# A change to a kernel

A Trainium2 kernel in Tile for eight cores. Each change is traced through the code before it is run; then its result is given, and at the end why.

## The inputs

From the reference program:

~~~python
kernel_name = 'mk_conv_seq_d1_conv_nhwc64_cd6556'
_drawn_inputs = setup_float32
def setup_float32(seed: int = 0):
    np.random.seed(seed)
    _w = jnp.asarray
    def _rec_inputs():
        import jax
        import jax.numpy as jnp
        _gk = jax.random.key(0)
        x = -7.109e-05 + 0.9999 * jax.random.normal(jax.random.fold_in(_gk, 1), (16, 256, 256, 64), jnp.float32)
        return x
    x = _rec_inputs()
    def _L0_conv_setup():
        import jax, jax.numpy as jnp
        import numpy as np
        B, H, W, C = (16, 256, 256, 64)
        M1, M2 = (20, 20)
        key = jax.random.key(0)
        k1, k2, k3, k4 = jax.random.split(key, 4)
        std = 5.0 / 3.0 * np.sqrt(2.0 / (C + C))
        points = jax.random.normal(k1, (B, H, W, C), dtype=jnp.float32)
        kernel_real = std * jax.random.normal(k2, (M1, M2, C, C), dtype=jnp.float32)
        kernel_imag = std * jax.random.normal(k3, (M1, M2, C, C), dtype=jnp.float32)
        w_lin = jax.random.normal(k4, (C, C), dtype=jnp.float32) / np.sqrt(C)
        return {'points': points, 'kernel_real': kernel_real, 'kernel_imag': kernel_imag, 'w_lin': w_lin}
    _L0_conv_all = _L0_conv_setup()
    _L0_conv_in = {k: v for k, v in _L0_conv_all.items() if k in ('kernel_real', 'kernel_imag', 'w_lin', )}
    del _L0_conv_all
    return {
        "x": x,
        "L0_conv_kernel_real": _L0_conv_in["kernel_real"],
        "L0_conv_kernel_imag": _L0_conv_in["kernel_imag"],
        "L0_conv_w_lin": _L0_conv_in["w_lin"],
    }
def setup_float32(seed=0):
    import zlib
    import numpy as np
    out = dict(_drawn_inputs(seed))
    spreads = {}
    factors = {}
    for name, (base, spread) in spreads.items():
        noise = np.random.default_rng([zlib.crc32(name.encode()), seed]).standard_normal(out[name].shape)
        drawn = base * np.exp(spread * noise) if base else spread * noise
        out[name] = jnp.asarray(drawn.astype(out[name].dtype))
    for name, factor in factors.items():
        out[name] = (out[name] * factor).astype(out[name].dtype)
    return out
def setup_inputs():
    return {k: jnp.asarray(v).astype(jnp.bfloat16) for k, v in setup_float32(0).items()}
~~~

## The kernel

This version passes the check below.

~~~python
import numpy as np
import ml_dtypes
from contextlib import ExitStack
from itertools import chain
from concourse import mybir
import concourse.bass as bass
from concourse.libnrt import logical_to_physical_core_id, get_dma_mask_from_physical
GROUP = [list(range(8))]
NARM = 256
SIZES = [2] * 8
START = [sum(SIZES[:i]) for i in range(len(SIZES))]
NG = len(SIZES)
LOCAL_X = 5
PW = 8
NBUF = 8
OUTSTANDING = 2
NST = 4
NPC = 32 // PW
def input_shard_spec():
    return {"x": (None, None, ("core_a", "core_b"), None)}
def _tables():
    bf = ml_dtypes.bfloat16
    h = np.arange(256)
    slots = np.array([(5 * r) // 2 + k for r in range(8) for k in range(3)])
    ang = 2 * np.pi * np.outer(h, slots - 10) / 256
    eh = np.stack([np.cos(ang), np.sin(ang)], 1) / 256.0
    eh = eh.reshape(2, 128, 48).transpose(1, 0, 2)
    ky = np.arange(20)
    beta = np.where(ky == 0, 1.0, 2.0)
    wf = np.zeros((8, 4, 32, 4, 2, 2, 20))
    ei = np.zeros((8, 40, 2, 32))
    for r in range(8):
        w = 32 * r + np.arange(32)
        th = 2 * np.pi * np.outer(w, ky) / 256
        c, s = np.cos(th), np.sin(th)
        for q in range(4):
            wf[r, q, :, q, 0, 0], wf[r, q, :, q, 0, 1] = c, -s
            wf[r, q, :, q, 1, 0], wf[r, q, :, q, 1, 1] = -s, -c
        ei[r, 0:20, 0], ei[r, 20:40, 0] = (beta * c).T, (-beta * s).T
        ei[r, 0:20, 1], ei[r, 20:40, 1] = (beta * s).T, (beta * c).T
    wf = wf.reshape(8, 128, 320)
    ei = ei.reshape(8, 40, 64)
    hb = np.zeros((2, 2, 32, 2, 128))
    for r in range(8):
        for k in range(3):
            if r % 2 == 1 and k == 0:
                continue
            a = 2 * np.pi * h * ((5 * r) // 2 + k - 10) / 256
            hb[:, 0, 3 * r + k] = np.cos(a).reshape(2, 128) / 256.0
            hb[:, 1, 3 * r + k] = -np.sin(a).reshape(2, 128) / 256.0
    hb = hb.reshape(128, 256)
    eye = np.eye(128)
    ex = np.zeros((2, 2, 2, 16, 3, 64))
    for par in range(2):
        for lq in range(2):
            for ih in range(16):
                i = 4 * ih + 2 * lq + par
                ex[par, lq, 0, ih, 0, i] = 1
                ex[par, lq, 1, ih, 1, i] = 1
                ex[par, lq, 1, ih, 2, i] = -1
    misc = np.concatenate([eh.reshape(128, 96), eye, ex.reshape(128, 192), hb], 1)
    pad = np.zeros((8, 128, 64))
    pad[:, 0:40] = ei
    return np.concatenate([np.broadcast_to(misc, (8, 128, 672)), wf, pad], 2).astype(bf)
def _phys(base, r, arm):
    return logical_to_physical_core_id(base + r, arm.node_id_4, trn_type="TRN2")
def arm_rank(arm):
    return int(arm.logical) % 8
def route_to_rank0(arm):
    lg = int(arm.logical)
    dst = _phys(lg - lg % 8, 0, arm)
    return dst % 8, arm.pa.rid, get_dma_mask_from_physical(arm.pa.phys, dst)
def arrivals(arm, ranks):
    base = int(arm.logical) - arm_rank(arm)
    return sum(bin(get_dma_mask_from_physical(_phys(base, r, arm), arm.pa.phys)).count("1") for r in ranks)
def kernel(tc, ins, outs):
    nc = tc.nc
    bf, f32 = mybir.dt.bfloat16, mybir.dt.float32
    x, out = ins["x"], outs[0]
    pid = nc.sync.partition_id()
    tab_d = nc.inline_tensor(_tables(), name="tab")
    with ExitStack() as st:
        const = st.enter_context(tc.sbuf_pool(name="const", bufs=1))
        xp = st.enter_context(tc.sbuf_pool(name="xp", bufs=14))
        xfp = st.enter_context(tc.sbuf_pool(name="xfp", bufs=2))
        rp = st.enter_context(tc.sbuf_pool(name="rp", bufs=NBUF))
        xtp = st.enter_context(tc.sbuf_pool(name="xtp", bufs=4))
        wk = st.enter_context(tc.sbuf_pool(name="wk", bufs=2))
        one = st.enter_context(tc.sbuf_pool(name="one", bufs=1))
        ex2 = st.enter_context(tc.sbuf_pool(name="ex2", bufs=2))
        pst = st.enter_context(tc.psum_pool(name="pst", bufs=2))
        pso = st.enter_context(tc.psum_pool(name="pso", bufs=2))
        psm = st.enter_context(tc.psum_pool(name="psm", bufs=4))
        nev = [0]
        def evac(out_ap, in_ap):
            nev[0] += 1
            if nev[0] % 2:
                return nc.vector.tensor_copy(out_ap, in_ap)
            return nc.scalar.copy(out_ap, in_ap)
        def psum(name="ps"):
            return psm.tile([128, 512], f32, name="ps")
        def sized(pool, name, n):
            return pool.tile([40, 3072], bf, name=name)[:, 0:1536 * n]
        xts = {}
        def x_rows(b, hh, off):
            return x[b, hh * 128:(hh + 1) * 128, bass.ds(off, 32), :].rearrange("h w c -> h (w c)")
        def behind(late, first, sync=True):
            kind = mybir.DependencyClass.Sync if sync else mybir.DependencyClass.NoSync
            tc.add_manual_dep(late.ins, first.ins.name, mybir.DependencyInfo(kind, mybir.DependencyReason.DATA), reason="order")
        def load_local(b, q, p, late=None):
            for hh in range(2):
                t = xp.tile([128, 2048], bf, name="xin")
                d = q.dma_start(out=t[:], in_=x_rows(b, hh, (p % 2) * 32))
                if late is not None:
                    behind(d, late)
                xts[(b, hh)] = t
        pid_a = nc.scalar.partition_id()
        misc = const.tile([128, 1056], bf, name="misc")
        nc.sync.dma_start(out=misc[:], in_=tab_d[bass.ds(pid, 1), :, :].rearrange("o p f -> (o p) f"))
        for hh in range(2):
            xts[(0, hh)] = xp.tile([128, 2048], bf, name="xin")
        for wh in range(2):
            for hh, (q, p) in enumerate(((nc.sync, pid), (nc.scalar, pid_a))):
                q.dma_start(out=xts[(0, hh)][:, 1024 * wh:1024 * wh + 1024],
                            in_=x[0, hh * 128:(hh + 1) * 128, bass.ds((p % 2) * 32 + 16 * wh, 16), :].rearrange("h w c -> h (w c)"))
        eh = misc[:, 0:96].rearrange("p (a s) -> p a s", a=2)
        ident = misc[:, 96:224]
        ex = misc[:, 224:416].rearrange("p (a i) -> p a i", a=3)
        hb = misc[:, 416:672].rearrange("p (a h) -> p a h", a=2)
        wf = misc[:, 672:992].rearrange("p (a b c) -> p a b c", a=4, b=2)
        ei = misc[0:40, 992:1056].rearrange("p (a b) -> p a b", a=2)
        for hh, (q, p) in enumerate(((nc.sync, pid), (nc.scalar, pid_a))):
            xts[(1, hh)] = xp.tile([128, 2048], bf, name="xin")
            q.dma_start(out=xts[(1, hh)][:], in_=x_rows(1, hh, (p % 2) * 32))
        akt = rp.tile([128, 8, 64 * PW], bf, name="buf")
        ak = akt[:].rearrange("p r f -> p (r f)")[:, 0:3840].rearrange("p (m f) -> p m f", f=256)
        off = (pid * 5) // 2
        for ri, nm in enumerate(("L0_conv_kernel_real", "L0_conv_kernel_imag")):
            src = ins[nm][bass.ds(off, 3)].rearrange("x (yb mm) (ih il) j -> (mm ih) (x yb) (il j)", mm=4, il=4)
            nc.sync.dma_start(out=ak[64 * ri:64 * ri + 64], in_=src)
        wl = one.tile([64, 64], bf, name="wl")
        nc.sync.dma_start(out=wl[:], in_=ins["L0_conv_w_lin"][:, :])
        load_local(2, nc.sync, pid)
        load_local(3, nc.sync, pid)
        kt = const.tile([128, 15, 4, 4, 16], bf, name="kt")
        wb = const.tile([128, 128], bf, name="wb")
        def setup_weights():
            for m0 in range(0, 15, 4):
                n = min(4, 15 - m0)
                pt = pst.tile([128, 4, 2, 128], bf, name="pt")
                for m in range(n):
                    for lq in range(2):
                        behind(nc.tensor.transpose(pt[:, m, lq, :], ak[:, m0 + m, 128 * lq:128 * lq + 128], ident), marks["wdft"], False)
                for m in range(n):
                    evac(kt[:, m0 + m], pt[:, m].rearrange("p l (a mm ih) -> p mm (l a) ih", a=2, mm=4))
                yield
            nc.vector.memset(wb[:], 0.0)
            ps = psum()
            for u in range(2):
                nc.tensor.matmul(ps[64 * u:64 * u + 64, 0:64], lhsT=wl[:], rhs=ident[0:64, 0:64], start=True, stop=True)
            for u in range(2):
                s = slice(64 * u, 64 * u + 64)
                nc.vector.tensor_add(wb[s, s], ps[s, 0:64], ident[s, s])
            yield
        mxs = []
        for t in range(2):
            mx = const.tile([128, 2, 3, 2, 60], bf, name="mx%d" % t)
            nc.gpsimd.memset(mx[:], 0.0)
            mxs.append(mx)
        tf = const.tile([40, 128, 32], bf, name="tf")
        nc.gpsimd.memset(tf[:], 0.0)
        marks = {}
        xsb, ags, tprs, talls, vs = {}, {}, {}, {}, {}
        def fwd(gi, g):
            b = START[gi] + g
            n = SIZES[gi]
            xin = [xts[(b, hh)] for hh in range(2)]
            if g == 0:
                xsb[gi] = sized(one, "xsb", n).rearrange("p (r k g c) -> p r k g c", r=8, k=3, g=n)
            xg = xsb[gi]
            f = wk.tile([48, 64, 32], bf, name="f")
            for half in range(2):
                pss = [psum(), psum()]
                for hh in range(2):
                    for u in range(2):
                        w4 = 2 * half + u
                        m = nc.tensor.matmul(pss[u][0:48, :], lhsT=eh[:, hh, :], rhs=xin[hh][:, 512 * w4:512 * w4 + 512], start=(hh == 0), stop=(hh == 1))
                        if gi == 1 and g == 0 and half == 0 and hh == 0:
                            behind(m, marks["po"], False)
                for u in range(2):
                    w4 = 2 * half + u
                    evac(f[:, :, 8 * w4:8 * w4 + 8], pss[u][0:48, :].rearrange("p (w c) -> p c w", c=64))
                yield
            f1 = wk.tile([128, 16, 2, 24], bf, name="f1")
            pt = pst.tile([128, 16, 2, 24], bf, name="pt")
            for cp in range(16):
                nc.tensor.transpose(pt[:, cp].rearrange("p a s -> p (a s)"), f[:, 4 * cp:4 * cp + 4, :].rearrange("p c w -> p (c w)"), ident[0:48, 0:48])
            for q in range(2):
                evac(f1[:, 8 * q:8 * q + 8], pt[:, 8 * q:8 * q + 8])
            yield
            for q in range(4):
                ps = psum()
                for cs in range(2):
                    marks["wdft"] = nc.tensor.matmul(ps[0:40, 0:384], lhsT=wf[:, q, cs, :], rhs=f1[:, :, cs, :], start=(cs == 0), stop=(cs == 1))
                evac(xg[:, :, :, g, q::4].rearrange("p s k c -> p (s k) c"), ps[0:40, 0:384].rearrange("p (c s) -> p s c", s=24))
            yield
        def a2a(gi):
            n = SIZES[gi]
            ag = ags[gi] = sized(ex2, "ag", n).rearrange("p (r k g c) -> p r k g c", r=8, k=3, g=n)
            with tc.collective(replica_groups=GROUP, shared_outs=[ag], sems=1, stream="x") as cc:
                (recv,) = cc.sems
                inc = cc.remote_dma_broadcast_einops(
                    ag.rearrange("p r k g c -> p r (k g c)"), xsb[gi].rearrange("p r k g c -> p r (k g c)"),
                    remote_sem=recv, rearrange="R p S f -> S p R f")
                cc.wait_inc(recv, inc, acquire=[ag])
        def mix(gi, mark=None):
            n = SIZES[gi]
            ag = ags[gi]
            xc = wk.tile([128, n, 3, 2, 20], bf, name="xc%d" % n)
            ps = psum()
            i, tot = 0, n * 48
            for g in range(n):
                for k in range(3):
                    o = (g * 3 + k) * 40
                    for r in range(8):
                        for par in range(2):
                            nc.tensor.matmul(ps[64 * par:64 * par + 64, o:o + 40], lhsT=ag[:, r, k, g, :], rhs=ident[0:40, 0:40], start=(i < 2), stop=(i >= tot - 2))
                            i += 1
                yield
            marks[mark] = evac(xc[:].rearrange("p g k a y -> p (g k a y)"), ps[:, 0:120 * n])
            pm = psum()
            for k in range(3):
                for y in range(20):
                    m = 20 * k + y
                    for par in range(2):
                        s = slice(64 * par, 64 * par + 64)
                        nc.tensor.matmul(pm[s, 2 * n * m:2 * n * m + 2 * n], lhsT=kt[s, m // 4, m % 4].rearrange("p a ih -> p (a ih)"),
                                         rhs=xc[s, :, k, :, y], start=(m == 0), stop=(m == 59))
                yield
            mx = mxs[gi % 2]
            pv = pm[:, 0:120 * n].rearrange("p (k y g a) -> p a k g y", k=3, y=20, g=n)
            for ri in range(2):
                evac(mx[:, ri, :, 0:n, 20:40], pv[:, ri])
            yield
            pq = psum()
            i, tot = 0, 12 * n
            for k in range(3):
                for g in range(n):
                    o = (k * n + g) * 64
                    for ri, win, rhs in ((0, 20, ex[:, 0]), (1, 20, ex[:, 2]), (0, 0, ex[:, 1]), (1, 0, ex[:, 0])):
                        nc.tensor.matmul(pq[0:40, o:o + 64], lhsT=mx[:, ri, k, g, win:win + 40], rhs=rhs, start=(i == 0), stop=(i == tot - 1))
                        i += 1
            tpr = tprs[gi] = wk.tile([40, 192 * n], bf, name="tpr%d" % n)
            evac(tpr[:], pq[0:40, 0:192 * n])
        def allg(gi):
            n = SIZES[gi]
            tall = talls[gi] = sized(ex2, "tall", n).rearrange("p (r f) -> p r f", r=8)
            with tc.collective(replica_groups=GROUP, shared_outs=[tall], sems=1, stream="x") as cc:
                (recv,) = cc.sems
                inc = cc.remote_dma_broadcast_einops(tall, tprs[gi][:], remote_sem=recv, repeat="R p f -> S p R f")
                cc.wait_inc(recv, inc, acquire=[tall])
        def make_v(gi, mark=None, split=False):
            n = SIZES[gi]
            tv = talls[gi].rearrange("p r (k f) -> p f (r k)", k=3)
            for q in range(2 * n):
                s = slice(32 * q, 32 * q + 32)
                marks[mark] = evac(tf[:, s, 0:24], tv[:, s, :])
                yield
            v = vs[gi] = wk.tile([128, 32, 64], bf, name="v")
            for gs in ([range(g, g + 1) for g in range(n)] if split else [range(n)]):
              for cq in range(4):
                ps = psum()
                for c in range(16):
                    for g in gs:
                        for ri in range(2):
                            q = 2 * g + ri
                            m = nc.tensor.matmul(ps[32 * q:32 * q + 32, 32 * c:32 * c + 32], lhsT=tf[:, g * 64 + cq * 16 + c, :], rhs=ei[:, ri, :], start=(c == 0), stop=(c == 15))
                            if split and g == 1 and c == 0:
                                behind(m, marks["po"], False)
                rows = slice(64 * gs[0], 64 * gs[-1] + 64)
                evac(v[rows, :, 16 * cq:16 * cq + 16], ps[rows].rearrange("p (c w) -> p w c", w=32))
                yield
        rnd = [0]
        writes = []
        feed = []
        def piece(gi, g, hh, pc, fd):
            b = START[gi] + g
            kk = slice(64 * g, 64 * g + 64)
            nq = PW // 8
            buf = rp.tile([128, 8, 512 * nq], bf, name="buf")
            xin, v = xts[(b, hh)], vs[gi]
            for w8 in range(nq):
                wq = pc * nq + w8
                pt = pst.tile([128, 4, 128], bf, name="pt")
                for j in range(4):
                    nc.tensor.transpose(pt[:, j, :], xin[:, 512 * wq + 128 * j:512 * wq + 128 * j + 128], ident)
                xt = xtp.tile([128, 4, 128], bf, name="xt")
                evac(xt[:], pt[:])
                po = pso.tile([128, 512], f32, name="po")
                nc.tensor.matmul(po[:], lhsT=hb[kk, hh, :], rhs=v[kk, 8 * wq:8 * wq + 8, :].rearrange("p w c -> p (w c)"), start=True, stop=False)
                for j in range(4):
                    marks["po"] = nc.tensor.matmul(po[:, 128 * j:128 * j + 128], lhsT=xt[:, j, :], rhs=wb[:], start=False, stop=(j == 3))
                evac(buf[:, 0, 512 * w8:512 * w8 + 512], po[:])
            rnd[0] += 1
            shared = [buf[:, 1:8, :]] + ([fd[0][:]] if fd else [])
            with tc.collective(replica_groups=GROUP, shared_outs=shared, sems=2 if fd else 1, alternate_barrier_sems=True, stream="s%d" % (rnd[0] % NST)) as cc:
                for arm in tc.SwitchCoreId([mybir.EngineType.Pool], n=NARM):
                    rank = arm_rank(arm)
                    dpid, rid, mask = route_to_rank0(arm)
                    if rank:
                        cc.remote_dma(buf[:, rank, :], buf[:, 0, :], remote_sem=cc.sems[0], pid=dpid, routing_id=rid, dma_engine_mask=mask)
                        if fd and rank == 1:
                            cc.remote_dma(fd[0][:], fd[1][:], remote_sem=cc.sems[1], pid=dpid, routing_id=rid, dma_engine_mask=mask)
                    else:
                        cc.wait_entry_barrier(synchronizes=[s for s in shared])
                        cc.wait_inc(cc.sems[0], arrivals(arm, range(1, 8)), acquire=[buf[:, 1:8, :]])
                        if fd:
                            cc.wait_inc(cc.sems[1], arrivals(arm, [1]), acquire=[fd[0][:]])
            dst = out[b, hh * 128:(hh + 1) * 128].rearrange("h (r w) c -> h r (w c)", r=8)[:, :, 512 * nq * pc:512 * nq * (pc + 1)]
            writes.append(nc.sync.dma_start(out=dst, in_=buf[:], cond=(pid == 0)))
            if OUTSTANDING and len(writes) > OUTSTANDING:
                behind(writes[-1], writes[-1 - OUTSTANDING])
        def x_feed(b, hh):
            t = xp.tile([128, 2048], bf, name="xin")
            xts[(b, hh)] = t
            s = xfp.tile([128, 2048], bf, name="xf")
            d = nc.scalar.dma_start(out=s[:], in_=x[b, hh * 128:(hh + 1) * 128, 0:32, :].rearrange("h w c -> h (w c)"), cond=(pid_a == 1))
            behind(d, marks["tf"])
            return t, s, b, hh
        def run(gen):
            for _ in gen:
                pass
        warm = const.tile([128, 512], bf, name="warm")
        nc.vector.memset(warm[:], 0.0)
        def keep_warm(n):
            pw = psum()
            for i in range(n):
                nc.tensor.matmul(pw[:], lhsT=warm[:, 0:128], rhs=warm[:], start=(i == 0), stop=(i == n - 1))
        keep_warm(14)
        run(fwd(0, 0))
        run(fwd(0, 1))
        a2a(0)
        run(setup_weights())
        run(mix(0, "xc"))
        load_local(4, nc.sync, pid, marks["xc"])
        allg(0)
        keep_warm(8)
        first_v = make_v(0, "tf", True)
        for _ in range(8):
            next(first_v)
        todo = [(b, hh) for b in range(LOCAL_X, 16) for hh in range(2)]
        def exch(gi):
            yield from mix(gi)
            allg(gi)
            yield
        def send(gi):
            a2a(gi)
            yield
        def background(gi):
            t = [fwd(1, 0), fwd(1, 1)] if gi == 0 else []
            if gi + 1 < NG:
                t.append(send(gi + 1))
            f = [fwd(gi + 2, g) for g in range(SIZES[gi + 2])] if gi + 2 < NG else []
            half = max(1, len(f) // 2)
            t += f[:half]
            if gi + 1 < NG:
                t.append(exch(gi + 1))
            t += f[half:]
            if gi + 1 < NG:
                t.append(make_v(gi + 1))
            return t
        CNT = {"make_v": lambda n: 4 + 2 * n, "fwd": lambda n: 4, "send": lambda n: 1, "exch": lambda n: 5 + n}
        npieces = 0
        for gi in range(NG):
            n = SIZES[gi]
            tasks = background(gi)
            chunks = sum(CNT[t.__name__](2) for t in tasks)
            bg = chain.from_iterable(tasks)
            tot = 2 * NPC * n
            done = 0
            for i in range(tot):
                g, hh, pc = i // (2 * NPC), (i // NPC) % 2, i % NPC
                fd = None
                if npieces % 4 == 3 and todo:
                    fd = x_feed(*todo.pop(0))
                npieces += 1
                piece(gi, g, hh, pc, fd)
                if fd:
                    t, s, fb, fh = fd
                    d = nc.scalar.dma_start(out=t[:], in_=x_rows(fb, fh, (pid_a % 2) * 32), cond=(pid_a > 0))
                    behind(d, marks["tf"])
                if npieces == 2:
                    run(first_v)
                want = (chunks * max(0, i - 1) + tot - 3) // (tot - 2) if gi == 0 else (chunks * (i + 1) + tot - 1) // tot
                while done < want:
                    next(bg, None)
                    done += 1
            run(bg)
~~~

## The check

Each version is built for the chip and then run in the instruction-level simulator with its race detector on. The run must end, and the outputs must be finite and agree with the reference within bounds. A version can fail by a data race, a semaphore race, a deadlock, NaN or inf, wrong values, a read of memory that it has not written, or a refusal by the build. The simulator fills memory that was never written with NaN and refuses most reads of bytes that still belong to an earlier tile. Tile gives a tile its slot at its first write; tiles of one tag take their slots in the order in which the code first writes them, while other ready work may be reordered; a deadlock over slots is found when the kernel is built.

## Change 1, to the kernel above

~~~diff
--- before.py
+++ after.py
@@ -58,10 +58,11 @@
                 ex[par, lq, 0, ih, 0, i] = 1
                 ex[par, lq, 1, ih, 1, i] = 1
                 ex[par, lq, 1, ih, 2, i] = -1
-    misc = np.concatenate([eh.reshape(128, 96), eye, ex.reshape(128, 192), hb], 1)
+    head = np.concatenate([eh.reshape(128, 96), eye], 1)
+    rest = np.concatenate([ex.reshape(128, 192), hb], 1)
     pad = np.zeros((8, 128, 64))
     pad[:, 0:40] = ei
-    return np.concatenate([np.broadcast_to(misc, (8, 128, 672)), wf, pad], 2).astype(bf)
+    return head.astype(bf), np.concatenate([np.broadcast_to(rest, (8, 128, 448)), wf, pad], 2).astype(bf)
 def _phys(base, r, arm):
     return logical_to_physical_core_id(base + r, arm.node_id_4, trn_type="TRN2")
 def arm_rank(arm):
@@ -77,8 +78,9 @@
     nc = tc.nc
     bf, f32 = mybir.dt.bfloat16, mybir.dt.float32
     x, out = ins["x"], outs[0]
-    pid = nc.sync.partition_id()
-    tab_d = nc.inline_tensor(_tables(), name="tab")
+    head_np, rest_np = _tables()
+    head_d = nc.inline_tensor(head_np, name="head_tab")
+    rest_d = nc.inline_tensor(rest_np, name="rest_tab")
     with ExitStack() as st:
         const = st.enter_context(tc.sbuf_pool(name="const", bufs=1))
         xp = st.enter_context(tc.sbuf_pool(name="xp", bufs=14))
@@ -101,6 +103,10 @@
             return psm.tile([128, 512], f32, name="ps")
         def sized(pool, name, n):
             return pool.tile([40, 3072], bf, name=name)[:, 0:1536 * n]
+        head = const.tile([128, 224], bf, name="head")
+        nc.sync.dma_start(out=head[:], in_=head_d[:, :])
+        pid = nc.sync.partition_id()
+        pid_a = nc.scalar.partition_id()
         xts = {}
         def x_rows(b, hh, off):
             return x[b, hh * 128:(hh + 1) * 128, bass.ds(off, 32), :].rearrange("h w c -> h (w c)")
@@ -114,30 +120,26 @@
                 if late is not None:
                     behind(d, late)
                 xts[(b, hh)] = t
-        pid_a = nc.scalar.partition_id()
-        misc = const.tile([128, 1056], bf, name="misc")
-        nc.sync.dma_start(out=misc[:], in_=tab_d[bass.ds(pid, 1), :, :].rearrange("o p f -> (o p) f"))
-        for hh in range(2):
-            xts[(0, hh)] = xp.tile([128, 2048], bf, name="xin")
+        xts[(0, 0)], xts[(0, 1)] = (xp.tile([128, 2048], bf, name="xin") for _ in range(2))
         for wh in range(2):
             for hh, (q, p) in enumerate(((nc.sync, pid), (nc.scalar, pid_a))):
                 q.dma_start(out=xts[(0, hh)][:, 1024 * wh:1024 * wh + 1024],
                             in_=x[0, hh * 128:(hh + 1) * 128, bass.ds((p % 2) * 32 + 16 * wh, 16), :].rearrange("h w c -> h (w c)"))
-        eh = misc[:, 0:96].rearrange("p (a s) -> p a s", a=2)
-        ident = misc[:, 96:224]
-        ex = misc[:, 224:416].rearrange("p (a i) -> p a i", a=3)
-        hb = misc[:, 416:672].rearrange("p (a h) -> p a h", a=2)
-        wf = misc[:, 672:992].rearrange("p (a b c) -> p a b c", a=4, b=2)
-        ei = misc[0:40, 992:1056].rearrange("p (a b) -> p a b", a=2)
-        for hh, (q, p) in enumerate(((nc.sync, pid), (nc.scalar, pid_a))):
-            xts[(1, hh)] = xp.tile([128, 2048], bf, name="xin")
-            q.dma_start(out=xts[(1, hh)][:], in_=x_rows(1, hh, (p % 2) * 32))
         akt = rp.tile([128, 8, 64 * PW], bf, name="buf")
         ak = akt[:].rearrange("p r f -> p (r f)")[:, 0:3840].rearrange("p (m f) -> p m f", f=256)
-        off = (pid * 5) // 2
+        off = (pid_a * 5) // 2
         for ri, nm in enumerate(("L0_conv_kernel_real", "L0_conv_kernel_imag")):
             src = ins[nm][bass.ds(off, 3)].rearrange("x (yb mm) (ih il) j -> (mm ih) (x yb) (il j)", mm=4, il=4)
-            nc.sync.dma_start(out=ak[64 * ri:64 * ri + 64], in_=src)
+            nc.scalar.dma_start(out=ak[64 * ri:64 * ri + 64], in_=src)
+        rest = const.tile([128, 832], bf, name="rest")
+        nc.sync.dma_start(out=rest[:], in_=rest_d[bass.ds(pid, 1), :, :].rearrange("o p f -> (o p) f"))
+        eh = head[:, 0:96].rearrange("p (a s) -> p a s", a=2)
+        ident = head[:, 96:224]
+        ex = rest[:, 0:192].rearrange("p (a i) -> p a i", a=3)
+        hb = rest[:, 192:448].rearrange("p (a h) -> p a h", a=2)
+        wf = rest[:, 448:768].rearrange("p (a b c) -> p a b c", a=4, b=2)
+        ei = rest[0:40, 768:832].rearrange("p (a b) -> p a b", a=2)
+        load_local(1, nc.sync, pid)
         wl = one.tile([64, 64], bf, name="wl")
         nc.sync.dma_start(out=wl[:], in_=ins["L0_conv_w_lin"][:, :])
         load_local(2, nc.sync, pid)
@@ -150,7 +152,7 @@
                 pt = pst.tile([128, 4, 2, 128], bf, name="pt")
                 for m in range(n):
                     for lq in range(2):
-                        behind(nc.tensor.transpose(pt[:, m, lq, :], ak[:, m0 + m, 128 * lq:128 * lq + 128], ident), marks["wdft"], False)
+                        behind(nc.tensor.transpose(pt[:, m, lq, :], ak[:, m0 + m, 128 * lq:128 * lq + 128], ident), marks["pe"], False)
                 for m in range(n):
                     evac(kt[:, m0 + m], pt[:, m].rearrange("p l (a mm ih) -> p mm (l a) ih", a=2, mm=4))
                 yield
@@ -184,7 +186,7 @@
                 for hh in range(2):
                     for u in range(2):
                         w4 = 2 * half + u
-                        m = nc.tensor.matmul(pss[u][0:48, :], lhsT=eh[:, hh, :], rhs=xin[hh][:, 512 * w4:512 * w4 + 512], start=(hh == 0), stop=(hh == 1))
+                        m = marks["pe"] = nc.tensor.matmul(pss[u][0:48, :], lhsT=eh[:, hh, :], rhs=xin[hh][:, 512 * w4:512 * w4 + 512], start=(hh == 0), stop=(hh == 1))
                         if gi == 1 and g == 0 and half == 0 and hh == 0:
                             behind(m, marks["po"], False)
                 for u in range(2):
@@ -194,14 +196,14 @@
             f1 = wk.tile([128, 16, 2, 24], bf, name="f1")
             pt = pst.tile([128, 16, 2, 24], bf, name="pt")
             for cp in range(16):
-                nc.tensor.transpose(pt[:, cp].rearrange("p a s -> p (a s)"), f[:, 4 * cp:4 * cp + 4, :].rearrange("p c w -> p (c w)"), ident[0:48, 0:48])
+                marks["pe"] = nc.tensor.transpose(pt[:, cp].rearrange("p a s -> p (a s)"), f[:, 4 * cp:4 * cp + 4, :].rearrange("p c w -> p (c w)"), ident[0:48, 0:48])
             for q in range(2):
                 evac(f1[:, 8 * q:8 * q + 8], pt[:, 8 * q:8 * q + 8])
             yield
             for q in range(4):
                 ps = psum()
                 for cs in range(2):
-                    marks["wdft"] = nc.tensor.matmul(ps[0:40, 0:384], lhsT=wf[:, q, cs, :], rhs=f1[:, :, cs, :], start=(cs == 0), stop=(cs == 1))
+                    marks["pe"] = nc.tensor.matmul(ps[0:40, 0:384], lhsT=wf[:, q, cs, :], rhs=f1[:, :, cs, :], start=(cs == 0), stop=(cs == 1))
                 evac(xg[:, :, :, g, q::4].rearrange("p s k c -> p (s k) c"), ps[0:40, 0:384].rearrange("p (c s) -> p s c", s=24))
             yield
         def a2a(gi):
@@ -218,14 +220,13 @@
             ag = ags[gi]
             xc = wk.tile([128, n, 3, 2, 20], bf, name="xc%d" % n)
             ps = psum()
-            i, tot = 0, n * 48
+            i, tot = 0, n * 24
             for g in range(n):
                 for k in range(3):
                     o = (g * 3 + k) * 40
                     for r in range(8):
-                        for par in range(2):
-                            nc.tensor.matmul(ps[64 * par:64 * par + 64, o:o + 40], lhsT=ag[:, r, k, g, :], rhs=ident[0:40, 0:40], start=(i < 2), stop=(i >= tot - 2))
-                            i += 1
+                        nc.tensor.matmul(ps[:, o:o + 40], lhsT=ag[:, r, k, g, :].unsqueeze(1).broadcast_to([40, 2, 64]), rhs=ident[0:40, 0:40], start=(i == 0), stop=(i == tot - 1))
+                        i += 1
                 yield
             marks[mark] = evac(xc[:].rearrange("p g k a y -> p (g k a y)"), ps[:, 0:120 * n])
             pm = psum()
@@ -338,9 +339,16 @@
                 nc.tensor.matmul(pw[:], lhsT=warm[:, 0:128], rhs=warm[:], start=(i == 0), stop=(i == n - 1))
         keep_warm(14)
         run(fwd(0, 0))
-        run(fwd(0, 1))
+        second, weights = fwd(0, 1), setup_weights()
+        next(weights)
+        next(second)
+        next(second)
+        next(weights)
+        next(second)
+        next(weights)
+        run(second)
         a2a(0)
-        run(setup_weights())
+        run(weights)
         run(mix(0, "xc"))
         load_local(4, nc.sync, pid, marks["xc"])
         allg(0)
~~~

### Trace

1. The hunks, in order.
- `_tables`: `misc` splits into `head` (128 x 224, no core axis) and `rest` plus `wf` and `pad` (8 x 128 x 832).
- Kernel start: `tab_d` becomes `head_d` and `rest_d`, and the `pid` call moves down.
- Prologue: an SBUF tile `head` is loaded on the sync queue, followed by both partition ids.
- Loads: image 0 comes before the rest table. The `ak` loads move to the scalar queue with `pid_a`. Image 1 goes through `load_local`. The views are re-indexed.
- `setup_weights` and `fwd`: `marks["wdft"]` becomes `marks["pe"]`, set at three sites.
- `mix`: two 64-row matmuls become one 128-row matmul with a broadcast stationary operand, and `tot` is 24n.
- Startup: `fwd(0, 1)` and `setup_weights` are interleaved, touching tags `pt`, `ps`, `f` and `f1`.

2. Table offsets. `head` is 96 + 128 = 224, read as `head[:, 0:96]` and `head[:, 96:224]`. The rest is `ex` 192, `hb` 256 (192:448), `wf` 320 (448:768), `pad` 64 (768:832). Each view matches its piece. `eh`, the identity, `ex` and `hb` do not depend on the core. `wf` and `ei` do, and `rest_d[bass.ds(pid, 1), :, :]` still selects them. `broadcast_to(rest, (8, 128, 448))` agrees with 192 + 256. Closed.

3. SBUF bytes per partition. The old `misc` is 1056 x 2 = 2112. The new tiles are 448 + 1664 = 2112.
- const: 2112 + kt 7680 + wb 256 + mx 2880 + tf 8192 + warm 1024 = 22144.
- xp 57344, xfp 8192, rp 65536, xtp 4096.
- wk: 2 x (4096 + 1536 + 480 + 768 + 4096) = 21952.
- one: 6144 + 128 = 6272. ex2: 24576.
The sum is 210112, against about 208 KiB. The margin is about 2,700 bytes and growth is nil; 448 and 1664 are both multiples of 64, so alignment to 32 or 64 bytes adds nothing. Closed.

4. Does any queue use the other engine's register? `nc.scalar.dma_start(out=ak[...])` uses `off = (pid_a * 5) // 2`. For core 7 this is 17, and `bass.ds(17, 3)` ends at 20, the length of the kernel axis. The sync loads use `pid`: image 0 through the `(q, p)` pair, the rest table, and `load_local(1, nc.sync, pid)`. `head` needs no id and is issued before either call. The output's `cond=(pid == 0)` is on sync. No register crosses engines.

5. Who writes each tile before its first read? `head` is written by its DMA before `eh` and `ident` are read, and `rest` before `wf`. The two `ak` loads write partitions 0:64 and 64:128, columns 0:3840. Transposes read `ak[:, m0 + m, ...]` for m up to 14, ending at 3840. Tile tracks these reads across queues, so queue order is not needed. The Trainium skill's DMA page warns that completion is not FIFO per issuing engine, and nothing here depends on it.

6. Slots of `xin`. First writes are images 0, 1, 2 and 3, two tiles each: eight of 14 slots. `xts[(0, 0)], xts[(0, 1)]` unpacks two distinct tiles, and the `wh` loop fills columns 0:1024 and 1024:2048 of both. `akt` remains the first `buf` tile of eight, and its release still follows the last transpose. Only its writing queue changed, so a later remote write into that slot stays behind the same readers.

7. The generator schedule by hand. `setup_weights` yields at m0 = 0, 4, 8, 12 and once after `wb`. `fwd` yields after half 0, half 1, the transposes and the wdft.
- `run(fwd(0, 0))` leaves `marks["pe"]` at its last wdft matmul.
- `next(weights)`: m0 = 0, ordered behind that matmul, so the key exists.
- Two `next(second)`: both halves; the mark is now the last `eh` matmul.
- `next(weights)`: m0 = 4. `next(second)`: transposes. `next(weights)`: m0 = 8, behind the last transpose.
- `run(second)`: wdft. `a2a(0)` follows with `xsb[0]` complete for g = 0 and g = 1.
- `run(weights)`: m0 = 12, n = 3, then `wb`.
All 15 `kt` entries are written before `mix(0)` reads them. `wb` is written before `piece`.

8. Could the new edges and two `pt` slots deadlock? First writes run: fwd(0,0), weights 0, weights 4, fwd(0,1), weights 8, weights 12. Each `pt` is filled and evacuated before its generator yields, so none waits on later traced work. Every edge from `marks["pe"]` goes to an instruction traced earlier. The `ps` tiles are also evacuated before each yield. Weights transposes may hold TensorE until `ak` lands, but that DMA waits on nothing in TensorE: its destination is a fresh slot and its queue's earlier work is image 0. No cycle.

9. `f` and `f1` have two buffers; fwd(0,0) and fwd(0,1) take one each. The weights generator uses neither. `evac` counts shift, and some `pt` tiles have copies from both engines. Can they collide in a bank? Tile serialises two engines on one bank within a tensor. Closed.

10. `mix`: the new stationary operand. `ag[:, r, k, g, :]` is [40, 64]; `unsqueeze(1)` gives [40, 1, 64]; the broadcast gives [40, 2, 64], columns 0..63 twice, M = 128. Dim 0 remains the partition dim. The output `ps[:, o:o + 40]` has 128 partitions, and rhs is [40, 40] with K = 40. Rows 0:64 and 64:128 both receive the transpose of `ag`, as the two old matmuls gave. Output width 40 is far under a bank.

11. Does accumulation still work with a single start? n = 2, `tot` = 48. At i = 0 (g = 0, k = 0, r = 0) start clears the bits of the bank over all four quadrants, because M = 128. At i = 1..7, o = 0 and the products add. At i = 8, o = 40: those bits are clear, so it overwrites, then adds. At i = 24, g = 1 and o = 120: overwrite. The last is i = 47 with o = 200, ending at 240 = 120n, and stop falls there. The old `i < 2` was needed because each half cleared only two quadrants. Nothing stale survives.

12. Is a step-0 dim legal in a stationary operand? Both operands are bf16 in SBUF starting at partition 0, with element alignment intact. The Trainium skill's TensorE page says fast weight load turns on at 128 non-fp32 weights and bounds the column step to -1,023..1,024; steps 0 and 1 are inside. It describes four chunks of 32 columns, and 64 is two whole chunks, so no chunk straddles the repeat. It does not say whether a two-dimensional stationary pattern is refused, so some risk of a build refusal remains. As a read, repetition creates no write hazard.

13. Task counts. `mix` still yields n + 3 + 1 times and `exch` once more, 5 + n, matching `CNT`. `fwd` keeps four yields. Collectives, streams and their semaphores are untouched, and every core issues them in the same order.

14. Weighing. No step found a certain fault. The riskiest new access is the stationary read `ag[:, r, k, g, :].unsqueeze(1).broadcast_to([40, 2, 64])`. Its values are closed by `ps[:, o:o + 40]` with `start=(i == 0)` covering all four quadrants. The remaining doubt is builder acceptance of that pattern, then the moved loads. The forecast is a pass.

Verdict before the run: it passes the check (chance of passing: 85 in 100).

### Result

The version was refused by the build.

~~~text
AssertionError: matmul: the stationary operand (lhsT) lowers to [[3072, 40], [0, 2], [1, 64]], which must be a [K, M] pattern with exactly one free dimension (got 3 dims including the partition dim); slice or rearrange lhsT so its free dims merge (the compiler back end: "RHS AP can only have one free dimension")
~~~

## Trying a fix

The message refuses `lhsT=ag[:, r, k, g, :].unsqueeze(1).broadcast_to([40, 2, 64])` in `mix`. Its [3072, 40] is the row step of the `ag` tile and its 40 partitions, [0, 2] the repeat, [1, 64] the channels. Step 0 twice and step 1 over 64 cannot merge into one dim, and a stationary operand may have only one free dimension. The change put this operand in; step 12 only left it as a doubt. This repair gives each half of `ps` the same 64 columns from plain slices. Adjacent columns of `ag` hold other data, and a duplicate of the whole tile needs 12288 bytes against about 2,700 free. So only these `mix` lines return to two matmuls, with `i < 2` and n * 48. The other stationary operands are single slices or merge.

~~~diff
--- before.py
+++ after.py
@@ -221,11 +221,12 @@
             xc = wk.tile([128, n, 3, 2, 20], bf, name="xc%d" % n)
             ps = psum()
-            i, tot = 0, n * 24
+            i, tot = 0, n * 48
             for g in range(n):
                 for k in range(3):
                     o = (g * 3 + k) * 40
                     for r in range(8):
-                        nc.tensor.matmul(ps[:, o:o + 40], lhsT=ag[:, r, k, g, :].unsqueeze(1).broadcast_to([40, 2, 64]), rhs=ident[0:40, 0:40], start=(i == 0), stop=(i == tot - 1))
-                        i += 1
+                        for par in range(2):
+                            nc.tensor.matmul(ps[64 * par:64 * par + 64, o:o + 40], lhsT=ag[:, r, k, g, :], rhs=ident[0:40, 0:40], start=(i < 2), stop=(i >= tot - 2))
+                            i += 1
                 yield
             marks[mark] = evac(xc[:].rearrange("p g k a y -> p (g k a y)"), ps[:, 0:120 * n])
~~~

Each `ag` stationary operand in `mix` is now a [40, 64] slice with one free dimension. The first two of 96 matmuls clear the bits of their own two quadrants, and the last two stop, as in the version that passed. No tile or byte is added. The moved loads, the split table and the interleaved startup stay; the build stopped before judging their slots and edges in full, so a hidden second fault remains the main risk, and a small one. Chance of passing: 88 in 100.

The patched version passed the check.

The run confirms that two plain-sliced matmuls per core slice build and pass, and that nothing behind the refusal fails the check; it was not run on a chip. The patch cures the fault but gives up the single 128-row matmul in `mix`. The text of the try prices only "a duplicate of the whole tile"; a [40, 8, 128] bf16 scratch tile per `g` and `k` takes 2048 bytes in one buffer, within the about 2,700 free. That route was not tried.

## Why change 1 failed

Two free dims with counts above 1 merge only if the outer step equals the inner count times the inner step, here 64 x 1 = 64, and a repeat has step 0. That a stationary operand needs exactly one free dim comes from the build's message. Before the change `lhsT=ag[:, r, k, g, :]` was one contiguous run, and `for par in range(2):` produced the second copy. The build stops at the operand, so no program exists.

The trace in hindsight. Step 12 went wrong. It met the right line and asked the right question, "Is a step-0 dim legal in a stationary operand?". It then leaned on fast weight load: "steps 0 and 1 are inside", "64 is two whole chunks". The constraint it used speaks of one column step, the elements between columns. A repeat of 64 columns has two steps, 1 within a copy and a jump back between copies, so a bound on one step cannot settle a pattern of two dims. Step 10 checked only the shape, M = 128, and not the lowered steps.

The printed code gave a hint: `kt[s, m // 4, m % 4].rearrange("p a ih -> p (a ih)")` merges its free dims before serving as `lhsT`, and every other matmul `lhsT` has one free dim. Step 14 kept builder acceptance as the remaining doubt, yet forecast a pass at 85.

The accumulation count of step 11, the byte total 210112 of step 3 and the yield order of step 7 recount correctly. The patched version keeps the tiles and the yield order of the last two, and it passed.

To carry over. When a change repeats, broadcasts or reshapes a matmul's `lhsT`, write out its lowered [step, count] list and confirm that the free dims merge into one; a step-0 repeat of a contiguous run of more than one element does not merge.
